# Transformer block: expert mixtures, masked second-order linear attention and softmax attention

A Trainium2 kernel in raw Bass, and a series of changes to it. Each change is traced through the code, then its result is given.

The kernel keeps the 2048 tokens in SBUF and runs its stages as blocks in which each engine has its own instruction stream, ordered against the others by counting semaphores. In `hla_block`, `layer_norm` transposes the normalised rows through `PS` banks 0 to 3 and leaves `xT`, its `F32R` part `xhi` and the rest `xlo`. Four trips of 512 columns follow: the tensor engine projects q and k into banks 0 and 1 and v through the same banks, and the scalar engine copies them out, counted by `s_proj` and `s_evac`. For 16 units per trip (8 head pairs by 2 batch rows), `scores` fills banks 2 and 3, the vector engine masks them into a ring of three `Am` buffers, `square` fills banks 4 and 5, and `output` fills banks 6 and 7. The pool engine splits the weights; of the activations, the `F32R` high parts come from the scalar engine and the low parts from the vector engine, so that three products stand for one fp32 product.

## The inputs

The reference program's inputs, by name, type and shape:

~~~text
L0_attn_x: float32 [8, 256, 128]
L0_attn_W_q: float32 [128, 1024]
L0_attn_W_k: float32 [128, 1024]
L0_attn_W_v: float32 [128, 1024]
L0_attn_W_o: float32 [1024, 128]
L0_ffn_Wr: float32 [128, 8]
L0_ffn_norm_w: float32 [8, 128]
L0_ffn_Wg: float32 [8, 128, 256]
L0_ffn_Wu: float32 [8, 128, 256]
L0_ffn_Wd: float32 [8, 256, 128]
L0_ffn_f_norm: float32 [128]
L0_ffn_fWg: float32 [128, 64]
L0_ffn_fWu: float32 [128, 64]
L0_ffn_fWd: float32 [64, 128]
L1_attn_W_q: float32 [128, 128]
L1_attn_W_k: float32 [128, 128]
L1_attn_W_v: float32 [128, 128]
L1_attn_W_o: float32 [128, 128]
L1_ffn_gate_w: float32 [128, 8]
L1_ffn_gate_b: float32 [8]
L1_ffn_sh_w1: float32 [128, 512]
L1_ffn_sh_b1: float32 [512]
L1_ffn_sh_w2: float32 [512, 128]
L1_ffn_sh_b2: float32 [128]
L1_ffn_ew1: float32 [8, 128, 512]
L1_ffn_eb1: float32 [8, 512]
L1_ffn_ew2: float32 [8, 512, 128]
L1_ffn_eb2: float32 [8, 128]
~~~

## The kernel

This version passes the check below. Parts that the changes do not touch are left out, as marked.

~~~python
from contextlib import ExitStack
import concourse.bass as bass
from concourse import mybir
F32 = mybir.dt.float32
F32R = mybir.dt.float32r
BF16 = mybir.dt.bfloat16
ALU = mybir.AluOpType
ACT = mybir.ActivationFunctionType
AX = mybir.AxisListType
P = 128
NB, T = 8, 256
NT = NB * T // P
TOK = NB * T
W512 = 512
NC = TOK // W512
NE = 8
SEQ = NE + 1
CAP = 512
NM = 4
MISC = 8
LN_EPS = 1e-5
RMS_EPS = 1e-6
def layer_norm(nc, g, sb, sem, mixture, split=True):
# ... lines 24 to 35 left out
    s_xT = sem("s_xT")
    s_xlo = sem("s_xlo")
    def pool_part(pool):
        pool.memset(eps_ln[:], LN_EPS).then_inc(s_eps, 1)
        pool.memset(eps_rms[:], RMS_EPS).then_inc(s_eps, 1)
    def act_part(act):
# ... lines 42 to 48 left out
        for k in range(NC):
            cols = slice(k * W512, (k + 1) * W512)
            act.wait_ge(s_tr, k + 1)
            act.activation(g["xT"][:, cols], PS[:, k, :], ACT.Copy).then_inc(s_xT, 1)
            if split:
                act.activation(g["xhi"][:, cols], PS[:, k, :], ACT.Copy).then_inc(s_xT, 1)
    def dve_part(dve):
        n = [0]
        def then(ins):
            n[0] += 1
            ins.then_inc(s_ln, 1)
            dve.wait_ge(s_ln, n[0])
# ... lines 61 to 81 left out
        def low(k):
            cols = slice(k * W512, (k + 1) * W512)
            dve.wait_ge(s_xT, 2 * (k + 1))
            dve.tensor_tensor(g["xlo"][:, cols], g["xT"][:, cols], g["xhi"][:, cols].bitcast(F32),
                              ALU.subtract).then_inc(s_xlo, 1)
        for t in range(NT):
            dve.tensor_scalar(xr[:, t, :], x[:, t, :], mean[:, t:t + 1], row_scale[:, t:t + 1],
# ... lines 89 to 94 left out
    def pe_part(pe):
        for t in range(NT):
            pe.wait_ge(s_xr, t + 1)
            ins = pe.transpose(PS[:, t // 4, (t % 4) * P:(t % 4 + 1) * P], xr[:, t, :], g["ident"][:])
            if t % 4 == 3:
                ins.then_inc(s_tr, 1)
    return pool_part, act_part, dve_part, pe_part, rms, s_xT, s_xlo
def mixture_block(nc, g, tag, kind, weights):
    x, xr, PS = g["x"], g["xr"], g["PS"]
    A = kind == "A"
    NF = 2 if A else 4
    NF0 = 1 if A else 4
    QF = 2 if A else 1
    UP = NM * P
    WC = UP + NF * P + MISC
    LAST = SEQ - 1
    with ExitStack() as c:
        def sb(name, shape, dt=F32):
            return c.enter_context(nc.sbuf_tensor(f"{tag}_{name}", shape, dt))
        def sem(name):
            return g["sem"](f"{tag}_{name}")
        pool_norm, act_norm, dve_norm, pe_norm, rms, s_xT, s_xlo = layer_norm(nc, g, sb, sem, kind)
        lg, ex, pr, top, sel, rank = (sb(n, [P, NT, NE]) for n in ("lg", "ex", "pr", "top", "sel", "rank"))
        mx, sm, rs = (sb(n, [P, NT]) for n in ("mx", "sm", "rs"))
# ... lines 119 to 129 left out
        wrow = [sb(f"wrow{i}", [P, TOK]) for i in range(3)]
        gate = [sb(f"gate{i}", [P, NF, W512]) for i in range(2)] if A else None
        hid = [sb(f"hid{i}", [P, NF, W512]) for i in range(2)]
        hhi = [sb(f"hhi{i}", [P, NF, W512], F32R) for i in range(2)]
        hlo = [sb(f"hlo{i}", [P, NF, W512], F32R) for i in range(2)]
        part = [sb(f"part{i}", [P, W512]) for i in range(2)]
        acc = sb("acc", [P, TOK])
        kept = sb("kept", [P, TOK])
# ... lines 138 to 165 left out
        SPLIT = 6 if A else 5
        n_first, n_second = (1, 2) if A else (2, 1)
        block = c.enter_context(nc.Block())
        def banks(n):
            return QF * feats(n)
        def feats(n):
            return 0 if isinstance(n, int) and n == 0 else NC * NF0 + (n - 1) * (NC * NF)
# ... lines 173 to 182 left out
        def _(sp):
            def load(n, i):
                sp.dma_start(raw[i][:], weights[bass.ds(n, 1)].rearrange("a p c -> (a p) c")).then_inc(s_raw[i], 16)
            load(0, 0)
            load(1, 1)
            with sp.Fori(2, LAST, 2) as n:
                sp.wait_ge(s_down, 4 * n - 4)
                load(n, 0)
                sp.wait_ge(s_down, 4 * n)
                load(n + 1, 1)
            sp.wait_ge(s_down, 4 * LAST - 4)
            load(LAST, 0)
        @block.gpsimd
        def _(pool):
            one = g["ones"][:, 0:1]
            def split(n, i, reused):
                at = n * SPLIT
                pool.wait_ge(s_raw[i], 8 * n + (16 if i == 0 else 8))
                if reused:
# ... lines 202 to 214 left out
                pool.tensor_tensor(dnhi[i][:], dn, one.to_broadcast([P, NF * P]), ALU.mult).then_inc(s_split, 1)
                pool.wait_ge(s_split, at + SPLIT - 2)
                pool.tensor_tensor(uplo[i][:], src, uphi[i][:].bitcast(F32), ALU.subtract).then_inc(s_split, 1)
                pool.tensor_tensor(dnlo[i][:], dn, dnhi[i][:].bitcast(F32), ALU.subtract).then_inc(s_split, 1)
                if A:
                    pool.wait_ge(s_split, at + SPLIT - 1)
            def weigh_acc(k, cols):
                pool.wait_ge(s_part, 4 + k + 1)
                pool.wait_ge(s_rowc, k + 1)
                pool.tensor_tensor(acc[:, cols], acc[:, cols], wrow[1][:, cols], ALU.mult).then_inc(s_comb, 1)
# ... lines 225 to 235 left out
            def add_bias(k, cols):
                pool.wait_ge(s_rowc, 8 + k + 1)
                pool.wait_ge(s_acc, 4 + k)
                pool.tensor_tensor(acc[:, cols], acc[:, cols], wrow[2][:, cols], ALU.add).then_inc(s_comb, 1)
            def add_rows(k, cols):
                tiles = slice(4 * k, 4 * k + 4)
                by = (g["fscale"][:, tiles].unsqueeze(2) if A else half[:].unsqueeze(2)).to_broadcast([P, 4, P])
                pool.tensor_tensor(xr[:, tiles, :], xr[:, tiles, :], by, ALU.mult).then_inc(s_skip, 1)
                pool.wait_ge(s_skip, 2 * k + 1)
                pool.tensor_tensor(x[:, tiles, :], x[:, tiles, :], xr[:, tiles, :], ALU.add).then_inc(s_skip, 1)
            first_extra, second_extra = (weigh_acc, add_kept) if A else (add_kept, add_bias)
            def add(n, extra=None, count=0):
                for k in range(NC):
                    cols = slice(k * W512, (k + 1) * W512)
                    if extra:
                        extra(k, cols)
# ... lines 252 to 278 left out
        def _(pe):
            def group(k):
                return slice(k * W512, (k + 1) * W512)
            def up(n, i, k):
                nf = NF0 if isinstance(n, int) and n == 0 else NF
                if k == 0:
                    pe.wait_ge(s_split, n * SPLIT + SPLIT)
                if isinstance(n, int) and n == 0:
                    pe.wait_ge(s_xlo, k + 1)
                for m in range(QF * nf):
                    q = QF * nf * k + m
# ... lines 290 to 301 left out
            def down(n, i, k):
# ... lines 303 to 312 left out
                ins.then_inc(s_down, 1)
            def rows(at, which, reuse):
                for k in range(NC):
                    if reuse or k >= 2:
                        pe.wait_ge(s_rowc, at + k - 1)
                    pe.matmul(PS[:, 2 + k % 2, :], which[:], g["wT"][:, group(k)], start=True, stop=True).then_inc(s_row, 1)
            def one_pass(n, i):
                up(n, i, 0)
                down(n - 1, 1 - i, NC - 1)
                rows(4 * n, pick[i], True)
                for k in range(1, NC):
                    up(n, i, k)
                    down(n, i, k - 1)
# ... lines 326 to 387 left out
        def _(act):
            def copy_rows(at, i, reuse=False):
                if reuse:
                    act.wait_ge(s_part, at - 4)
                    if i == 1:
                        act.wait_ge(s_comb, 4 * n_first)
                for k in range(NC):
                    act.wait_ge(s_row, at + k + 1)
                    act.activation(wrow[i][:, k * W512:(k + 1) * W512], PS[:, 2 + k % 2, :], ACT.Copy).then_inc(s_rowc, 1)
            def step(n, i, k):
                first = isinstance(n, int) and n == 0
# ... lines 399 to 415 left out
                if A:
                    if not (first and k < 2):
                        act.wait_ge(s_down, 4 * n + k - 1)
                    for m in range(nf):
                        act.wait_ge(s_gu, feats(n) + nf * k + m + 1)
                        act.activation(hhi[k % 2][:, m, :], hid[k % 2][:, m, :], ACT.Copy).then_inc(s_hhi, 1)
            def one_pass(n, i):
                step(n, i, 0)
                copy_rows(4 * n, i, True)
                for k in range(1, NC):
                    step(n, i, k)
# ... lines 427 to 433 left out
            for k in range(NC):
                act.wait_ge(s_wtr, k + 1)
                act.activation(g["wT"][:, k * W512:(k + 1) * W512], PS[0:32, 2 + k % 2, :], ACT.Copy).then_inc(s_wT, 1)
            step(2, 0, 0)
            copy_rows(0, 1)
# ... lines 439 to 449 left out
        def _(dve):
            n_rt = [0]
            def then(ins):
                n_rt[0] += 1
                ins.then_inc(s_rt, 1)
                dve.wait_ge(s_rt, n_rt[0])
            def over(a):
                return a.unsqueeze(2).to_broadcast([P, NT, NE])
# ... lines 458 to 467 left out
            def route_softmax():
                dve.wait_ge(s_ex, 1)
                then(dve.tensor_reduce(sm[:], ex[:], AX.X, ALU.add))
                then(dve.reciprocal(rs[:], sm[:]))
                then(dve.tensor_tensor(pr[:], ex[:], over(rs[:]), ALU.mult))
# ... lines 473 to 486 left out
            def route_chosen():
                dve.wait_ge(s_sel, 1)
                then(dve.tensor_tensor(pr[:], pr[:], sel[:], ALU.mult))
                then(dve.tensor_reduce(sm[:], pr[:], AX.X, ALU.add))
# ... lines 491 to 524 left out
            def hidden(n, k):
                first = isinstance(n, int) and n == 0
                nf = NF0 if first else NF
                if A:
                    for m in range(nf):
                        at = feats(n) + nf * k + m
                        q = 2 * (nf * k + m) + 1
                        dve.wait_ge(s_gelu, at + 1)
                        dve.wait_ge(s_ring, banks(n) + q + 1)
                        dve.tensor_tensor(hid[k % 2][:, m, :], gate[k % 2][:, m, :], PS[:, 4 + q % 4, :],
                                          ALU.mult).then_inc(s_gu, 1)
            def weigh(n, i, k):
                cols = slice(k * W512, (k + 1) * W512)
                zero, one = (isinstance(n, int) and n == m for m in (0, 1))
                dve.wait_ge(s_down, 4 * n + k + 1)
# ... lines 540 to 547 left out
            def one_pass(n, i):
                for k in range(NC):
                    hidden(n, k)
                    low(dve, n, k)
                    if k:
                        weigh(n, i, k - 1)
                    else:
                        weigh(n - 1, 1 - i, NC - 1)
# ... lines 556 to 576 left out
            early(1, 1)
            route_places()
            early(1, 2)
            route_weights()
            early(1, 3)
            one_pass(2, 0)
            with dve.Fori(3, LAST - 1, 2) as n:
                one_pass(n, 1)
                one_pass(n + 1, 0)
            one_pass(LAST - 1, 1)
            one_pass(LAST, 0)
            weigh(LAST, 0, NC - 1)
            for k in range(NC):
                tiles = slice(4 * k, 4 * k + 4)
                dve.wait_ge(s_back, k + 1)
                got = PS[:, 4 + k, :].rearrange("p (t d) -> p t d", t=4)
                dve.scalar_tensor_tensor(out=x[:, tiles, :], in0=got, scalar=0.5, in1=x[:, tiles, :],
                                         op0=ALU.mult, op1=ALU.add).then_inc(s_fin, 1)
def hla_block(nc, g, tag, W):
    x, PS = g["x"], g["PS"]
    HP = 8
    UN = 2 * HP
    DK = 64
    BLK = 3 * P
    DEPTH = 3
    with ExitStack() as c:
        def sb(name, shape, dt=F32):
            return c.enter_context(nc.sbuf_tensor(f"{tag}_{name}", shape, dt))
        def sem(name):
            return g["sem"](f"{tag}_{name}")
        pool_norm, act_norm, dve_norm, pe_norm, _, s_xT, s_xlo = layer_norm(nc, g, sb, sem, None)
        w = {n: sb("w" + n, [P, HP * P]) for n in "qkv"}
        whi = {n: sb("whi" + n, [P, HP * P], F32R) for n in "qkv"}
        wlo = {n: sb("wlo" + n, [P, HP * P], F32R) for n in "qkv"}
        wo = sb("wo", [P, HP, P])
        xbhi, xblo = sb("xbhi", [P, W512], F32R), sb("xblo", [P, W512], F32R)
        V = sb("V", [P, 4, HP * P])
        qT = [sb(f"qT{i}", [P, W512]) for i in range(2)]
        kT = [sb(f"kT{i}", [P, W512]) for i in range(2)]
        qkhi = [sb(f"qkhi{i}", [P, 2, W512], F32R) for i in range(2)]
        qklo = [sb(f"qklo{i}", [P, 2, W512], F32R) for i in range(2)]
        Am = [sb(f"Am{i}", [P, 2, BLK]) for i in range(DEPTH)]
        Ahi = [sb(f"Ahi{i}", [P, 2, T], F32R) for i in range(DEPTH)]
        Alo = [sb(f"Alo{i}", [P, 2, T], F32R) for i in range(DEPTH)]
        Wm = [sb(f"Wm{i}", [P, 2, BLK]) for i in range(2)]
        OT = sb("OT", [P, HP, W512])
        s_w = {n: sem("s_w" + n) for n in "qkvo"}
        s_whi = sem("s_whi")
        s_wlo = sem("s_wlo")
        s_xb = sem("s_xb")
        s_proj = sem("s_proj")
        s_evac = sem("s_evac")
        s_qklo = sem("s_qklo")
        s_Ahi = sem("s_Ahi")
        s_Alo = sem("s_Alo")
        s_A = sem("s_A")
        s_Am = sem("s_Am")
        s_W = sem("s_W")
        s_Wm = sem("s_Wm")
        s_O = sem("s_O")
        s_OT = sem("s_OT")
        s_res = sem("s_res")
        block = c.enter_context(nc.Block())
        @block.sync
        def _(sp):
            for n in "qkv":
                sp.dma_start(w[n][:], W[n]).then_inc(s_w[n], 16)
            sp.dma_start(wo[:], W["o"]).then_inc(s_w["o"], 16)
        @block.gpsimd
        def _(pool):
            pool_norm(pool)
            for i, n in enumerate("qkv"):
                pool.wait_ge(s_w[n], 16)
                pool.tensor_tensor(whi[n][:], w[n][:], g["ones"][:, 0:1].to_broadcast([P, HP * P]),
                                   ALU.mult).then_inc(s_whi, 1)
                pool.wait_ge(s_whi, i + 1)
                pool.tensor_tensor(wlo[n][:], w[n][:], whi[n][:].bitcast(F32), ALU.subtract).then_inc(s_wlo, 1)
        @block.scalar
        def _(act):
            act_norm(act)
            with act.Fori(0, NC) as it:
                def copy(dst, j, bank):
                    act.wait_ge(s_proj, 26 * it + j + 1)
                    act.activation(dst, PS[:, bank, :], ACT.Copy).then_inc(s_evac, 1)
                def copy_qk(h):
                    j = 2 * h if h < 2 else 8 + 2 * h
                    if h >= 2:
                        act.wait_ge(s_A, 32 * it + 4 * (h - 1))
                    for i, full in ((0, qT), (1, kT)):
                        act.wait_ge(s_proj, 26 * it + j + i + 1)
                        act.activation(qkhi[h % 2][:, i, :], PS[:, i, :], ACT.Copy)
                        act.activation(full[h % 2][:], PS[:, i, :], ACT.Copy).then_inc(s_evac, 1)
                def high_a(u):
                    act.wait_ge(s_Am, 32 * it + 2 * u + 2)
                    if u >= DEPTH:
                        act.wait_ge(s_W, 32 * it + 2 * (u - DEPTH) + 2)
                    act.activation(Ahi[u % DEPTH][:], Am[u % DEPTH][:, :, 0:T], ACT.Copy).then_inc(s_Ahi, 1)
                def copy_o(h):
                    act.wait_ge(s_O, UN * it + 2 * h + 2)
                    act.activation(OT[:, h, :], PS[:, 6 + h % 2, :], ACT.Copy).then_inc(s_OT, 1)
                copy_qk(0)
                copy_qk(1)
                for j in range(8):
                    if j == 6:
                        high_a(0)
                    copy(V[:, j // 2, j % 2 * W512:(j % 2 + 1) * W512], 4 + j, j % 2)
                high_a(1)
                for u in range(UN):
                    if u + 2 < UN:
                        high_a(u + 2)
                    if u % 2 == 0 and u // 2 + 2 < HP:
                        copy_qk(u // 2 + 2)
                    if u % 2 == 0 and u:
                        copy_o(u // 2 - 1)
                copy_o(HP - 1)
        @block.vector
        def _(dve):
            dve_norm(dve)
            dve.wait_ge(s_xlo, NC)
            with dve.Fori(0, NC) as it:
                dve.tensor_copy(xbhi[:], g["xhi"][:, bass.ds(it * W512, W512)]).then_inc(s_xb, 1)
                dve.tensor_copy(xblo[:], g["xlo"][:, bass.ds(it * W512, W512)]).then_inc(s_xb, 1)
                def mask(u, full, done, dst, bank, used):
                    for h in range(2):
                        n = 32 * it + 2 * u + h
                        dve.wait_ge(full, n + 1)
                        if used is not None:
                            dve.wait_ge(*used(h))
                        dve.tensor_tensor(dst[u % len(dst)][:, h, :], PS[:, bank + h, 0:BLK], g["tri"][:],
                                          ALU.mult).then_inc(done, 1)
                def mask_a(u):
                    mask(u, s_A, s_Am, Am, 2,
                         (lambda h: (s_W, 32 * it + 2 * (u - DEPTH) + h + 1)) if u >= DEPTH else None)
                def mask_w(u):
                    mask(u, s_W, s_Wm, Wm, 4, (lambda h: (s_O, UN * it + u - 1)) if u >= 2 else None)
                def low_qk(h):
                    j = 2 * h if h < 2 else 8 + 2 * h
                    for i, full in ((0, qT), (1, kT)):
                        dve.wait_ge(s_evac, 24 * it + j + i + 1)
                        if h >= 2:
                            dve.wait_ge(s_A, 32 * it + 4 * (h - 1))
                        dve.tensor_tensor(qklo[h % 2][:, i, :], full[h % 2][:], qkhi[h % 2][:, i, :].bitcast(F32),
                                          ALU.subtract).then_inc(s_qklo, 1)
                def low_a(u):
                    dve.wait_ge(s_Ahi, UN * it + u + 1)
                    if u >= DEPTH:
                        dve.wait_ge(s_W, 32 * it + 2 * (u - DEPTH) + 2)
                    dve.tensor_tensor(Alo[u % DEPTH][:], Am[u % DEPTH][:, :, 0:T], Ahi[u % DEPTH][:].bitcast(F32),
                                      ALU.subtract).then_inc(s_Alo, 1)
                low_qk(0)
                low_qk(1)
                mask_a(0)
                mask_a(1)
                low_a(0)
                low_a(1)
                for u in range(UN):
                    if u + 2 < UN:
                        mask_a(u + 2)
                    mask_w(u)
                    if u + 2 < UN:
                        low_a(u + 2)
                    if u % 2 == 0 and u // 2 + 2 < HP:
                        low_qk(u // 2 + 2)
                for j in range(2):
                    dve.wait_ge(s_proj, 26 * it + 24 + j + 1)
                    rows = x[:, bass.ds(it * 4 + 2 * j, 2), :]
                    dve.tensor_tensor(rows, rows, PS[:, 4 + j, 0:2 * P].rearrange("p (t d) -> p t d", t=2),
                                      ALU.add).then_inc(s_res, 1)
        @block.tensor
        def _(pe):
            def proj(bank, lhs, rhs):
                (lh, ll), (rh, rl) = lhs, rhs
                pe.matmul(PS[:, bank, :], lh, rh, start=True, stop=False)
                pe.matmul(PS[:, bank, :], lh, rl, start=False, stop=False)
                pe.matmul(PS[:, bank, :], ll, rh, start=False, stop=True).then_inc(s_proj, 1)
            pe_norm(pe)
            pe.wait_ge(s_wlo, 3)
            pe.wait_ge(s_w["o"], 16)
            pe.wait_ge(s_xlo, NC)
            with pe.Fori(0, NC) as it:
                turn = bass.ds(it * W512, W512)
                def proj_qk(h):
                    j = 2 * h if h < 2 else 8 + 2 * h
                    for i, n in enumerate("qk"):
                        if j + i >= 2:
                            pe.wait_ge(s_evac, 24 * it + j + i - 1)
                        cols = slice(h * P, (h + 1) * P)
                        proj(i, (whi[n][:, cols], wlo[n][:, cols]), (g["xhi"][:, turn], g["xlo"][:, turn]))
                def proj_v(j):
                    rows, cols = slice(j // 2 * P, (j // 2 + 1) * P), slice(j % 2 * W512, (j % 2 + 1) * W512)
                    pe.wait_ge(s_evac, 24 * it + j + 3)
                    proj(j % 2, (xbhi[:, rows], xblo[:, rows]), (whi["v"][:, cols], wlo["v"][:, cols]))
                def scores(u):
                    h, b = divmod(u, 2)
                    pe.wait_ge(s_qklo, 2 * HP * it + 2 * h + 2)
                    for i in range(2):
                        if u:
                            pe.wait_ge(s_Am, 32 * it + 2 * u - 2 + i + 1)
                        d, at = slice(i * DK, (i + 1) * DK), b * T
                        k, q = kT[h % 2][d, :], qT[h % 2][d, :]
                        hi, lo = qkhi[h % 2][d, :, :], qklo[h % 2][d, :, :]
                        for n, (kk, qq) in enumerate(((hi, hi), (hi, lo), (lo, hi))):
                            pe.matmul(PS[:, 2 + i, 0:T], kk[:, 1, at:at + P], qq[:, 0, at:at + T],
                                      start=n == 0, stop=n == 2)
                        pe.matmul(PS[:, 2 + i, T:BLK], k[:, at + P:at + T], q[:, at + P:at + T],
                                  start=True, stop=True).then_inc(s_A, 1)
                def square(u):
                    pe.wait_ge(s_Alo, UN * it + u + 1)
                    for i in range(2):
                        if u:
                            pe.wait_ge(s_Wm, 32 * it + 2 * u - 2 + i + 1)
                        a = Am[u % DEPTH][:, i, :]
                        hi, lo = Ahi[u % DEPTH][:, i, :], Alo[u % DEPTH][:, i, :]
                        for n, (aa, bb) in enumerate(((hi, hi), (hi, lo), (lo, hi))):
                            pe.matmul(PS[:, 4 + i, 0:T], aa[:, 0:P], bb, start=n == 0, stop=n == 2)
                        pe.matmul(PS[:, 4 + i, T:BLK], a[:, P:T], a[:, P:T], start=True, stop=False)
                        pe.matmul(PS[:, 4 + i, T:BLK], a[:, T:BLK], a[:, T:BLK],
                                  start=False, stop=True).then_inc(s_W, 1)
                def output(u):
                    h, b = divmod(u, 2)
                    if u == 0:
                        pe.wait_ge(s_evac, 24 * it + 12)
                    if b == 0 and h >= 2:
                        pe.wait_ge(s_OT, HP * it + h - 1)
                    pe.wait_ge(s_Wm, 32 * it + 2 * u + 2)
                    bank, at = PS[:, 6 + h % 2, :], b * T
                    for j in range(2):
                        for i in range(2):
                            d = slice(i * DK, (i + 1) * DK)
                            v = V[:, 2 * b + j, (2 * h + i) * DK:(2 * h + i + 1) * DK]
                            wm = Wm[u % 2][:, i, :]
                            src = wm[:, 0:T] if j == 0 else wm[:, T:BLK]
                            ins = pe.matmul(bank[d, at + j * P:at + T], v, src, start=(b == 0 and j == 0),
                                            stop=(b == 1 and j == 1), skip_group_check=True)
                    ins.then_inc(s_O, 1)
                proj_qk(0)
                proj_qk(1)
                pe.wait_ge(s_xb, 2 * it + 2)
                for j in range(8):
                    if j == 4:
                        scores(0)
                    proj_v(j)
                scores(1)
                for u in range(UN):
                    if u % 2 == 0 and u // 2 + 2 < HP:
                        proj_qk(u // 2 + 2)
                    if u + 2 < UN:
                        scores(u + 2)
                    square(u)
                    if u:
                        output(u - 1)
                output(UN - 1)
                pe.wait_ge(s_OT, HP * it + HP)
                for j in range(2):
                    for t in range(2):
                        for h in range(HP):
                            rows = slice((2 * j + t) * P, (2 * j + t + 1) * P)
                            ins = pe.matmul(PS[:, 4 + j, t * P:(t + 1) * P], OT[:, h, rows], wo[:, h, :],
                                            start=(h == 0), stop=(h == HP - 1))
                    ins.then_inc(s_proj, 1)
def attention_block(nc, g, tag, W, cst):
    x, PS = g["x"], g["PS"]
    G, J = 4, 4
    H, DH = 16, 8
    SCALE = DH ** -0.5
    BLK = 3 * P
    with ExitStack() as c:
        def sb(name, shape, dt=F32):
            return c.enter_context(nc.sbuf_tensor(f"{tag}_{name}", shape, dt))
        def sem(name):
            return g["sem"](f"{tag}_{name}")
        pool_norm, act_norm, dve_norm, pe_norm, _, s_xT, _ = layer_norm(nc, g, sb, sem, None, split=False)
        w = sb("w", [P, 4, P])
        wrot = sb("wrot", [P, 2, P])
        cs = sb("cs", [P, 2 * T])
        spread = sb("spread", [P, 4, G, P])
        spreadr = sb("spreadr", [P, 4, G, P], F32R)
        unit = sb("unit", [P, H, P])
        unitr = sb("unitr", [P, H, P], F32R)
        maskf = sb("maskf", [P, 4 * P])
        maskb = sb("maskb", [P, 4 * P], BF16)
        identb = sb("identb", [P, P], BF16)
        xb = [sb(f"xb{i}", [P, T]) for i in range(2)]
        tq = sb("tq", [P, 2, 2 * T])
        qk = sb("qk", [P, 2, T])
        qkhi, qklo = sb("qkhi", [P, 2, T], F32R), sb("qklo", [P, 2, T], F32R)
        S = [sb(f"S{i}", [P, 2, G, T], F32R) for i in range(2)]
        V = [sb(f"V{i}", [P, 2, H, 32]) for i in range(2)]
        nmax = sb("nmax", [P, 2, H])
        nhi = sb("nhi", [P, 2, H], F32R)
        mp = sb("mp", [P, 2, 32])
        mT = [sb(f"mT{i}", [P, BLK], F32R) for i in range(2)]
        PT = sb("PT", [P, G, J, BLK])
        OT = sb("OT", [P, G, T])
        rden = sb("rden", [P, 2, H])
        at = sb("at", [P, 2, P])
        atT = sb("atT", [P, 2, P])
        s_w = sem("s_w")
        s_set = sem("s_set")
        s_setp = sem("s_setp")
        s_xb = sem("s_xb")
        s_proj = sem("s_proj")
        s_v = sem("s_v")
        s_rot = sem("s_rot")
        s_hi = sem("s_hi")
        s_spread = sem("s_spread")
        s_S = sem("s_S")
        s_s1 = sem("s_s1")
        s_mx = sem("s_mx")
        s_mp = sem("s_mp")
        s_mtr = sem("s_mtr")
        s_mT = sem("s_mT")
        s_s2 = sem("s_s2")
        s_p = sem("s_p")
        s_pv = sem("s_pv")
        s_ot = sem("s_ot")
        s_otr = sem("s_otr")
        s_at = sem("s_at")
        s_atr = sem("s_atr")
        s_atT = sem("s_atT")
        s_o = sem("s_o")
        s_res = sem("s_res")
        SETUP = 8
        block = c.enter_context(nc.Block())
        @block.sync
        def _(sp):
            for dst, src in ((w, W), (cs, cst["cs"]), (spread, cst["spread"]), (unit, cst["unit"]), (maskf, cst["mask"])):
                sp.dma_start(dst[:], src).then_inc(s_w, 16)
        @block.gpsimd
        def _(pool):
            pool_norm(pool)
            for i in range(2):
                pool.memset(V[i][:], 0.0).then_inc(s_setp, 1)
            for i in range(2):
                pool.memset(mT[i][:].bitcast(F32), 0.0).then_inc(s_setp, 1)
        @block.scalar
        def _(act):
            def high(m):
                act.wait_ge(s_rot, 3 * m + 2)
                act.activation(qkhi[:], qk[:], ACT.Copy).then_inc(s_hi, 1)
            def split_values(m, i):
                act.wait_ge(s_proj, 2 * m + 2)
                act.activation(V[i][:, :, :, 0:DH], PS[:, 6, 0:T].rearrange("p (t h d) -> p t h d", t=2, d=DH),
                               ACT.Copy).then_inc(s_v, 1)
            def spread_copies(m, i, bs):
                for b in bs:
                    act.wait_ge(s_spread, 4 * m + b + 1)
                    act.activation(S[i][:, b % 2, b // 2 * 2:b // 2 * 2 + 2, :],
                                   PS[:, 7 - b % 2, :].rearrange("p (g t) -> p g t", g=2), ACT.Copy).then_inc(s_S, 1)
            def maxima(m, i):
                act.wait_ge(s_mtr, m + 1)
                act.activation(mT[i][0:32, P:BLK], PS[0:32, 6, 0:T], ACT.Copy).then_inc(s_mT, 1)
                act.activation(mT[i][0:32, 0:P], PS[0:32, 6, P:T], ACT.Copy).then_inc(s_mT, 1)
            def exps(n, bs):
                for b in bs:
                    act.wait_ge(s_s2, 8 * n + b + 1)
                    if not (isinstance(n, int) and n == 0):
                        act.wait_ge(s_pv, 4 * n - 3 + b // 2)
                    gq, j = b // 2, b % 2 * 2
                    act.activation(PT[:, gq, j:j + 2, :], PS[:, j:j + 2, P:W512], ACT.Exp, scale=SCALE).then_inc(s_p, 1)
            def transposed(t):
                act.wait_ge(s_atr, t + 1)
                act.activation(atT[:], PS[:, 4, 0:T].rearrange("p (t q) -> p t q", t=2), ACT.Copy).then_inc(s_atT, 1)
            def turn(n, i, front=True, tail=True):
                exps(n, (0,))
                if front:
                    high(n + 1)
                exps(n, (1,))
                if front:
                    split_values(n + 1, 1 - i)
                exps(n, (2,))
                if tail:
                    transposed(n - 1)
                if front:
                    spread_copies(n + 1, 1 - i, (0, 1))
                exps(n, (3,))
                if front:
                    spread_copies(n + 1, 1 - i, (2, 3))
                exps(n, (4, 5, 6, 7))
                if front:
                    maxima(n + 1, 1 - i)
            act_norm(act)
            act.wait_ge(s_setp, 4)
            act.wait_ge(s_set, SETUP)
            high(0)
            split_values(0, 0)
            spread_copies(0, 0, range(4))
            maxima(0, 0)
            turn(0, 0, tail=False)
            with act.Fori(0, NB // 2 - 1) as pair_of_turns:
                n = 2 * pair_of_turns + 1
                turn(n, 1)
                turn(n + 1, 0)
            turn(NB - 1, 1, front=False)
            transposed(NB - 1)
        @block.vector
        def _(dve):
            def rows_in_place(m, i):
                dve.tensor_copy(xb[i][:], g["xT"][:, m * T:(m + 1) * T] if isinstance(m, int)
                                else g["xT"][:, bass.ds(m * T, T)]).then_inc(s_xb, 1)
            def rotate(m):
                dve.wait_ge(s_proj, 2 * m + 1)
                both = cs[:].unsqueeze(1).to_broadcast([P, 2, 2 * T])
                dve.tensor_tensor(tq[:], PS[:, 6:8, :], both, ALU.mult).then_inc(s_rot, 1)
                dve.wait_ge(s_rot, 3 * m + 1)
                dve.tensor_tensor(qk[:], tq[:, :, 0:T], tq[:, :, T:2 * T], ALU.add).then_inc(s_rot, 1)
            def rests(m):
                dve.wait_ge(s_hi, m + 1)
                dve.tensor_tensor(qklo[:], qk[:], qkhi[:].bitcast(F32), ALU.subtract).then_inc(s_rot, 1)
            def maxima(m, bs):
                for b in bs:
                    qt, a, j = b % 2, b // 8, b // 2 % 4
                    dve.wait_ge(s_s1, 16 * m + b + 1)
                    K = P * (qt + 1)
# ... lines 991 to 993 left out
            def pack(m):
                dve.wait_ge(s_mx, 16 * m + 16)
                dve.tensor_copy(nhi[:], nmax[:]).then_inc(s_mp, 1)
                dve.wait_ge(s_mp, 3 * m + 1)
                dve.tensor_copy(mp[:, :, 0:H], nhi[:].bitcast(F32)).then_inc(s_mp, 1)
                dve.tensor_tensor(mp[:, :, H:2 * H], nmax[:], nhi[:].bitcast(F32), ALU.subtract).then_inc(s_mp, 1)
            def weighted_values(n, b):
                dve.wait_ge(s_pv, 4 * n + 2 * b + 2)
                dve.tensor_copy(OT[:, 2 * b:2 * b + 2, :],
                                PS[:, 4 + b, :].rearrange("p (g t) -> p g t", g=2)).then_inc(s_ot, 1)
            def normalised(t):
                for qt in range(2):
# ... lines 1006 to 1008 left out
                    dve.wait_ge(s_at, 4 * t + 2 * qt + 1)
                    dve.tensor_tensor(at[:, qt, :].rearrange("p (h d) -> p h d", d=DH), got[:, :, 0:DH],
                                      rden[:, qt, :].unsqueeze(2).to_broadcast([P, H, DH]),
                                      ALU.mult).then_inc(s_at, 1)
            def residual(t):
                dve.wait_ge(s_o, t + 1)
                rows = x[:, bass.ds(2 * t, 2), :]
                dve.tensor_tensor(rows, rows, PS[:, 5, 0:T].rearrange("p (t d) -> p t d", t=2),
                                  ALU.add).then_inc(s_res, 1)
# ... lines 1018 to 1063 left out
        def _(pe):
            def project(m):
                cols = bass.ds(m * T, T)
                for p in (1, 0):
                    if p == 0 and not (isinstance(m, int) and m == 0):
                        pe.wait_ge(s_mT, 2 * m)
                    pe.matmul(PS[:, 6 + p, 0:T], w[:, p, :], g["xT"][:, cols], start=True, stop=True)
                    ins = pe.matmul(PS[:, 6 + p, T:2 * T], wrot[:, p, :], g["xT"][:, cols], start=True, stop=True)
                ins.then_inc(s_proj, 1)
            def project_v(m, i):
                pe.wait_ge(s_xb, m + 1)
                pe.wait_ge(s_rot, 3 * m + 1)
                for t in range(2):
                    ins = pe.matmul(PS[:, 6, t * P:(t + 1) * P], xb[i][:, t * P:(t + 1) * P], w[:, 2, :],
                                    start=True, stop=True)
                ins.then_inc(s_proj, 1)
            def spread_out(m, bs):
                pe.wait_ge(s_rot, 3 * m + 3)
                for b in bs:
# ... lines 1083 to 1086 left out
                    for e in range(2):
                        p, gr = b % 2, b // 2 * 2 + e
                        dst = PS[:, 7 - b % 2, e * T:(e + 1) * T]
                        pe.matmul(dst, spreadr[:, 2 * p, gr, :], qkhi[:, p, :], start=True, stop=False)
                        ins = pe.matmul(dst, spreadr[:, 2 * p + 1, gr, :], qklo[:, p, :], start=False, stop=True)
                    ins.then_inc(s_spread, 1)
            def scores_down(m, i, bs):
# ... lines 1094 to 1108 left out
            def maxima(m):
                pe.wait_ge(s_mp, 3 * m + 3)
                for t in range(2):
                    ins = pe.transpose(PS[0:32, 6, t * P:(t + 1) * P], mp[:, t, :], g["ident"][:])
                ins.then_inc(s_mtr, 1)
            def scores(n, i, b):
                gr = b // 2
                if b == 0:
                    pe.wait_ge(s_mT, 2 * n + 2)
                if not (isinstance(n, int) and n == 0 and b < 2):
                    pe.wait_ge(s_p, 8 * n + b - 1)
                for e in range(2):
                    j = b % 2 * 2 + e
                    pe.matmul(PS[:, j, P:W512], unitr[:, 4 * gr + j, :], mT[i][:], start=True, stop=False,
                              skip_group_check=True)
                    pe.matmul(PS[:, j, P:3 * P], identb[:], maskb[:, 2 * P:4 * P], start=False, stop=False,
                              skip_group_check=True)
                for e in range(2):
                    j = b % 2 * 2 + e
                    r = slice(32 * j, 32 * j + 32)
                    pe.matmul(PS[:, j, 0:T], S[i][r, 1, gr, P:T], S[i][r, 0, gr, :],
                              start=False, stop=True, skip_group_check=True)
                    ins = pe.matmul(PS[:, j, T:2 * T], S[i][r, 1, gr, 0:P], S[i][r, 0, gr, :],
                                    start=False, stop=True, skip_group_check=True)
                ins.then_inc(s_s2, 1)
# ... lines 1134 to 1144 left out
            def token_major(t):
                pe.wait_ge(s_ot, 2 * t + 2)
                for qt in range(2):
                    for gr in range(G):
                        ins = pe.transpose(PS[:, 4 + qt, gr * P:(gr + 1) * P], OT[:, gr, qt * P:(qt + 1) * P],
                                           g["ident"][:])
                    ins.then_inc(s_otr, 1)
            def transposed(t):
                pe.wait_ge(s_at, 4 * t + 4)
                for qt in range(2):
                    ins = pe.transpose(PS[:, 4, qt * P:(qt + 1) * P], at[:, qt, :], g["ident"][:])
                ins.then_inc(s_atr, 1)
            def output(t):
                pe.wait_ge(s_atT, t + 1)
                for qt in range(2):
                    ins = pe.matmul(PS[:, 5, qt * P:(qt + 1) * P], atT[:, qt, :], w[:, 3, :], start=True, stop=True)
                ins.then_inc(s_o, 1)
# ... lines 1162 to 1208 left out
def macaron(nc, a, out, stages=6):
    with ExitStack() as ctx:
        def sb(name, shape, dt=F32):
            return ctx.enter_context(nc.sbuf_tensor(name, shape, dt))
        g = {
# ... lines 1214 to 1216 left out
            "PS": ctx.enter_context(nc.psum_tensor("PS", [P, 8, W512], F32)),
# ... lines 1218 to 1222 left out
        s_in = ctx.enter_context(nc.semaphore("s_in"))
        s_out = ctx.enter_context(nc.semaphore("s_out"))
        tokens = "(t p) d -> p t d"
        held = []
        def sem(name):
            held.append(nc.alloc_semaphore(name))
            return held[-1]
# ... lines 1230 to 1232 left out
            def _(sp):
                sp.dma_start(g["x"][:], a["x"].rearrange(tokens, p=P)).then_inc(s_in, 16)
                for name in small:
                    sp.dma_start(g[name][:], a[name]).then_inc(s_in, 16)
                sp.wait_ge(s_in, 16 * (len(small) + 1))
        def mixture(kind, tag):
            mixture_block(nc, g, tag, kind, a["mix" + kind])
        def hla():
            hla_block(nc, g, "h", {n: a["hla_w" + n] for n in "qkvo"})
        def attention():
            attention_block(nc, g, "a", a["att_w"], {"cs": a["cs"], "spread": a["spread"], "unit": a["unit"], "mask": a["mask"]})
# ... lines 1244 to 1255 left out
            def _(sp):
                sp.dma_start(out.rearrange(tokens, p=P), g["x"][:]).then_inc(s_out, 16)
                sp.wait_ge(s_out, 16)
def _constants():
# ... lines 1260 to 1262 left out
    H, DH = 16, 8
# ... lines 1264 to 1266 left out
    later = np.where(i[:, None] < i[None, :], off, f(0))
    laterT = later.T.copy()
    j = np.arange(NE)
    c = {
        "ident": np.eye(P, dtype=f), "strict": (i[:, None] < i[None, :]).astype(f), "ones": one,
        "tri": np.concatenate([le, one, le], 1),
        "order": np.tile((NE - j).astype(f)[None], (P, 1)),
# ... lines 1274 to 1279 left out
    spread = np.zeros((P, 4, 4, P), f)
    for part, terms in enumerate(((0, 1), (2, 3), (0, 2), (1, 3))):
        for gr in range(4):
            for jj in range(4):
# ... lines 1284 to 1293 left out
def _layout(inputs):
# ... lines 1295 to 1304 left out
    FA = v["L0_ffn_Wg"].shape[2]
# ... lines 1306 to 1336 left out
def kernel(**inputs):
# ... lines 1338 to 1343 left out
    args = {k[3:]: nc.dram_tensor(k, z.shape, _mybir.dt.from_np(z.dtype), kind="ExternalInput").ap()
            for k, z in arrays.items()}
    out = nc.dram_tensor("out", (TOK, P), _mybir.dt.float32, kind="ExternalOutput").ap()
# ... lines 1347 to 1350 left out
~~~

## The check

Each version is built for the chip and then run in the instruction-level simulator with its race detector on. The run must end, and the outputs must be finite and agree with the reference within bounds. A version can fail by a data race (a PSUM bank conflict among them), a semaphore race, a deadlock, NaN or inf, wrong values, a read of memory that it has not written, or a refusal by the build. The simulator fills memory that was never written with NaN and refuses most reads of bytes that still belong to an earlier tile.

## Change 1, to the kernel above

~~~diff
--- before.py
+++ after.py
@@ -774,10 +774,7 @@
                             pe.wait_ge(s_Am, 32 * it + 2 * u - 2 + i + 1)
                         d, at = slice(i * DK, (i + 1) * DK), b * T
                         k, q = kT[h % 2][d, :], qT[h % 2][d, :]
-                        hi, lo = qkhi[h % 2][d, :, :], qklo[h % 2][d, :, :]
-                        for n, (kk, qq) in enumerate(((hi, hi), (hi, lo), (lo, hi))):
-                            pe.matmul(PS[:, 2 + i, 0:T], kk[:, 1, at:at + P], qq[:, 0, at:at + T],
-                                      start=n == 0, stop=n == 2)
+                        pe.matmul(PS[:, 2 + i, 0:T], k[:, at:at + P], q[:, at:at + T], start=True, stop=True)
                         pe.matmul(PS[:, 2 + i, T:BLK], k[:, at + P:at + T], q[:, at + P:at + T],
                                   start=True, stop=True).then_inc(s_A, 1)
                 def square(u):
~~~

In `scores`, the three `F32R` matmuls over `qkhi` and `qklo` that fill columns `0:T` become one fp32 matmul over `kT` and `qT`. Two things are to be checked: whether `qT` and `kT` are complete at the `s_qklo` wait and stay unchanged until `s_A` counts the reads, and whether two `start=True` matmuls in one `PS` bank leave columns `0:T` and `T:BLK` both correct.

`copy_qk(h)` writes `qT[h % 2]` and `kT[h % 2]` and raises `s_evac` after each. `low_qk(h)` waits for those two counts, reads both tensors and raises `s_qklo`, so `2 * HP * it + 2 * h + 2` follows both copies. The next writer in the trip, `copy_qk(h + 2)`, waits for `s_A` at `32 * it` + 4(h + 1), the count that the last matmul of `scores(2h + 1)` gives. The new matmul stands before the counting one, and the Trainium skill, "TensorE: Matmul & The Clock Gate", states that matmuls complete in program order. The next trip's `copy_qk(0)` waits for an `s_proj` count issued behind every `scores`. Both tensors hold still while they are read.

In bank 2 + i the first matmul writes columns 0:256 and the second 256:384. By the Trainium skill, "PSUM — Partial Sum Buffer", a starting matmul clears the bank's written bits, not its data, and overwrites its own elements. Columns `0:T` keep their values, no matmul accumulates onto them, and `mask` reads after `s_A`.

Verdict: it passes the check.

Result: the version passed the check.

## Change 2, on top of change 1

~~~diff
--- before.py
+++ after.py
@@ -750,9 +750,9 @@
                 pe.matmul(PS[:, bank, :], lh, rl, start=False, stop=False)
                 pe.matmul(PS[:, bank, :], ll, rh, start=False, stop=True).then_inc(s_proj, 1)
             pe_norm(pe)
-            pe.wait_ge(s_wlo, 3)
+            pe.wait_ge(s_wlo, 2)
+            pe.wait_ge(s_xlo, 2)
             pe.wait_ge(s_w["o"], 16)
-            pe.wait_ge(s_xlo, NC)
             with pe.Fori(0, NC) as it:
                 turn = bass.ds(it * W512, W512)
                 def proj_qk(h):
@@ -768,7 +768,7 @@
                     proj(j % 2, (xbhi[:, rows], xblo[:, rows]), (whi["v"][:, cols], wlo["v"][:, cols]))
                 def scores(u):
                     h, b = divmod(u, 2)
-                    pe.wait_ge(s_qklo, 2 * HP * it + 2 * h + 2)
+                    pe.wait_ge(s_evac, 24 * it + (2 if h == 0 else 10 + 2 * h))
                     for i in range(2):
                         if u:
                             pe.wait_ge(s_Am, 32 * it + 2 * u - 2 + i + 1)
@@ -808,6 +808,8 @@
                     ins.then_inc(s_O, 1)
                 proj_qk(0)
                 proj_qk(1)
+                pe.wait_ge(s_wlo, 3)
+                pe.wait_ge(s_xlo, NC)
                 pe.wait_ge(s_xb, 2 * it + 2)
                 for j in range(8):
                     if j == 4:
~~~

The tensor engine's opening waits become `s_wlo` 2 and `s_xlo` 2, the full counts move behind `proj_qk(1)`, and `scores` waits on `s_evac` instead of `s_qklo`. Two things are to be checked: whether `low_qk` has read `qT`, `kT` and `qkhi` before `copy_qk` overwrites them, and whether the early counts cover all that `proj_qk` reads and the `PS` banks it overwrites.

`copy_qk(h)` with h >= 2 runs in iteration `u` = 2h - 4, behind `high_a(2h - 2)`, which waits for `s_Am` at `32 * it` + 4h - 2, the end of `mask_a(2h - 2)`. On the vector engine `low_qk(0)` and `low_qk(1)` precede `mask_a(0)`, and a later `low_qk(h - 2)` closes iteration 2h - 8, ahead of `mask_a(2h - 2)` in iteration 2h - 4. That queue is strict FIFO (the Trainium skill, "PSUM — Partial Sum Buffer"), so `low_qk` has read the buffers. Across trips, `square(15)` waits for `low_a(15)`, which follows `low_qk(7)`. The new `s_evac` counts, 2, 12 and 10 + 2h, each reach the k copy of their head; head 1 needs only 4.

`s_wlo` at 2 covers the q and k weights, the first two that the pool engine splits. `s_xlo` at 2 includes `low(1)`, which saw `s_xT` at 4: both copies out of banks 0 and 1 are over, and columns 0:512 exist. `proj_qk` touches nothing else in trip 0. The v weights, later columns and banks 2 and 3 come behind the waits for 3 and `NC`.

Verdict: it passes the check.

Result: the version passed the check.

## Change 3, to the kernel above

~~~diff
--- before.py
+++ after.py
@@ -750,9 +750,9 @@
                 pe.matmul(PS[:, bank, :], lh, rl, start=False, stop=False)
                 pe.matmul(PS[:, bank, :], ll, rh, start=False, stop=True).then_inc(s_proj, 1)
             pe_norm(pe)
-            pe.wait_ge(s_wlo, 3)
+            pe.wait_ge(s_wlo, 2)
+            pe.wait_ge(s_xlo, 2)
             pe.wait_ge(s_w["o"], 16)
-            pe.wait_ge(s_xlo, NC)
             with pe.Fori(0, NC) as it:
                 turn = bass.ds(it * W512, W512)
                 def proj_qk(h):
@@ -811,6 +811,8 @@
                     ins.then_inc(s_O, 1)
                 proj_qk(0)
                 proj_qk(1)
+                pe.wait_ge(s_wlo, 3)
+                pe.wait_ge(s_xlo, NC)
                 pe.wait_ge(s_xb, 2 * it + 2)
                 for j in range(8):
                     if j == 4:
~~~

The tensor engine's opening waits become `s_wlo` 2 and `s_xlo` 2, and the waits for 3 and `NC` move into the loop after `proj_qk(1)`. Two things are to be checked: whether `s_xlo` at 2 means that `act_norm` is done with `PS` banks 0 and 1, and whether `proj_qk(0)` and `proj_qk(1)` read only weights and columns which the early counts cover.

The scalar engine raises `s_xT` twice per bank, once for the `xT` copy and once for the `xhi` copy of `PS[:, k, :]`. `low(k)` waits for `2 * (k + 1)` before it raises `s_xlo`. A count of 2 therefore includes `low(1)`, which saw `s_xT` at 4, so all four reads of banks 0 and 1 are over. `proj_qk` writes only these two banks, and `proj_qk(1)` also waits for `s_evac` at `24 * it` + 1 and + 2, the copies of head 0. In the loop, banks 2 and 3 are first written by `scores(0)`, behind the in-loop wait for `NC` = 4, which means `s_xT` at 8.

`proj_qk` reads `whi` and `wlo` of q and k and the `turn` columns of `xhi` and `xlo`. The pool engine splits q, k, v in that order and waits for `s_whi` before each `wlo`, so `s_wlo` at 2 covers all four weight tensors. In trip 0 `turn` is columns 0:512, written before `low(0)` counts; trips 1 to 3 come after trip 0's wait for `NC`. The v weights are first read in `proj_v`, behind `s_wlo` at 3. Every early read and write is covered.

Verdict: it passes the check.

Result: the version passed the check.

## Change 4, on top of change 3

~~~diff
--- before.py
+++ after.py
@@ -781,21 +781,19 @@
                         pe.matmul(PS[:, 2 + i, T:BLK], k[:, at + P:at + T], q[:, at + P:at + T],
                                   start=True, stop=True).then_inc(s_A, 1)
                 def square(u):
-                    pe.wait_ge(s_Alo, UN * it + u + 1)
                     for i in range(2):
+                        pe.wait_ge(s_Am, 32 * it + 2 * u + i + 1)
                         if u:
                             pe.wait_ge(s_Wm, 32 * it + 2 * u - 2 + i + 1)
-                        a = Am[u % DEPTH][:, i, :]
-                        hi, lo = Ahi[u % DEPTH][:, i, :], Alo[u % DEPTH][:, i, :]
-                        for n, (aa, bb) in enumerate(((hi, hi), (hi, lo), (lo, hi))):
-                            pe.matmul(PS[:, 4 + i, 0:T], aa[:, 0:P], bb, start=n == 0, stop=n == 2)
+                        a = Am[u % 2][:, i, :]
+                        pe.matmul(PS[:, 4 + i, 0:T], a[:, 0:P], a[:, 0:T], start=True, stop=True)
                         pe.matmul(PS[:, 4 + i, T:BLK], a[:, P:T], a[:, P:T], start=True, stop=False)
                         pe.matmul(PS[:, 4 + i, T:BLK], a[:, T:BLK], a[:, T:BLK],
                                   start=False, stop=True).then_inc(s_W, 1)
                 def output(u):
                     h, b = divmod(u, 2)
                     if u == 0:
-                        pe.wait_ge(s_evac, 24 * it + 12)
+                        pe.wait_ge(s_evac, 24 * it + 10)
                     if b == 0 and h >= 2:
                         pe.wait_ge(s_OT, HP * it + h - 1)
                     pe.wait_ge(s_Wm, 32 * it + 2 * u + 2)
~~~

`square` now multiplies fp32 `Am[u % 2]` directly, waiting on `s_Am` per half instead of `s_Alo`, and the first `output` waits for ten `s_evac` counts instead of twelve. Two things are to be checked: whether every part of `V` that `output` reads has been copied by then, and whether `Am[u % 2]` is the buffer that `mask_a(u)` wrote.

Copies `j` = 2c and 2c + 1 fill `V[:, c, :]`, and the eight copies bring `s_evac` from 4 to 12 within a trip. `output(0)` reads chunks 0 and 1, complete at 8; `output(1)` needs copy 6, count 11. Both are called after iteration 0, where `proj_qk(2)` has waited for 11 and 12, so `V` is in place.

`mask` writes `dst[u % len(dst)]` and `Am` has 3 buffers, so `mask_a(3)` and `mask_a(6)` write `Am[0]`, which `square(2)` and `square(4)` now read. `square(2)` waits for `s_Wm` at 3 from `mask_w(1)`, queued after `mask_a(3)`: it multiplies unit 3's matrix, a wrong value that only the final comparison shows.

The first half of `mask_a(6)` waits for `s_A` at 13, from `scores(6)`, and `s_W` at 7, from `square(3)`. In iteration 4 `square(4)` stands right behind `scores(6)`, and its own waits, `s_Am` at 9 and `s_Wm` at 7, are already met. Its first half ends with `s_W` at 9, which `mask_a(6)` does not await. The vector engine overwrites `Am[0][:, 0, :]` while `square(4)` reads it: a data race, met during the run.

Verdict: it fails with a data race.

Result: the version failed with a data race.

~~~text
RaceCondition: Single-core race (core 0)
WRITE(h_Am0) without proper synchronization with prior op READ(h_Am0) which is PE instruction #877, but this WRITE is only synchronized with PE instructions through #872.
Prior Instruction I-3511 :  PE Matmult wait:S[h_s_Wm]>=R[PE_tmp_3421] out=[dt.float32@PS_set+2048:[[4096, 128], [1, 256]]] in=[dt.float32@h_Am0_set:[[768, 128], [1, 256]], dt.float32@h_Am0_set:[[768, 128], [1, 128]]] start_tensor_calc=True stop_tensor_calc=True tile_size=(128, 128) tile_position=(0, 0) 
Current Instruction I-2897 : DVE TensorTensor wait:S[h_s_W]>=R[DVE_tmp_2822] out=[dt.float32@h_Am0_set:[[768, 128], [1, 384]]] in=[dt.float32@PS_set+1024:[[4096, 128], [1, 384]], dt.float32@tri_set:[[384, 128], [1, 384]]] op=AluOpType.mult  update:S[h_s_Am]++1
~~~

## Change 5, on top of change 3

~~~diff
--- before.py
+++ after.py
@@ -809,10 +809,10 @@
                             ins = pe.matmul(bank[d, at + j * P:at + T], v, src, start=(b == 0 and j == 0),
                                             stop=(b == 1 and j == 1), skip_group_check=True)
                     ins.then_inc(s_O, 1)
+                pe.wait_ge(s_xlo, it + 1)
                 proj_qk(0)
                 proj_qk(1)
                 pe.wait_ge(s_wlo, 3)
-                pe.wait_ge(s_xlo, NC)
                 pe.wait_ge(s_xb, 2 * it + 2)
                 for j in range(8):
                     if j == 4:
~~~

The in-loop `s_xlo` wait for `NC` after `proj_qk(1)` is replaced by a wait for `it + 1` before `proj_qk(0)`. Two things are to be checked: whether `s_xlo` at `it + 1`, with the opening wait for 2, covers what `proj_qk` reads and overwrites, and whether the `s_xb` wait guarantees that `PS` banks 2 and 3 have been read before `scores(0)` writes them.

Trip `it` reads columns `it * W512` onward, 512 wide. `low(it)` waits for `s_xT` at 2(it + 1), both scalar copies of that group, then writes `xlo` and brings `s_xlo` to it + 1. The new wait therefore covers the columns of `turn`. In trip 0 the opening wait for 2 also includes `low(1)`, hence `s_xT` at 4, so `act_norm` has left banks 0 and 1. Later trips start behind `pe.wait_ge(s_OT, HP * it + HP)`, whose last count comes from `copy_o(7)`, queued after `copy_qk(7)` on the scalar engine.

The two `tensor_copy` instructions that raise `s_xb` stand behind the vector engine's own `dve.wait_ge(s_xlo, NC)`. `s_xb` at 2 thus implies `s_xlo` at 4, and `low(3)` saw `s_xT` at 8, so all eight reads of banks 0 to 3 are over. `scores(0)` is issued at `j` = 4, after that wait. In later trips the last reader of banks 2 and 3 is `mask_a(15)`; `square(15)` waited for `low_a(15)`, which needs `high_a(15)`, which needs `s_Am` at `32 * it` + 32. Both places are ordered.

Verdict: it passes the check.

Result: the version passed the check.
